# A change to a kernel

A Trainium2 kernel in Tile. Each change is traced through the code before it is run; then its result is given, and at the end why.

## The inputs

The reference program's inputs, by name, type and shape:

~~~text
x: float32 [16, 64, 64, 128]
L0_conv_wf0: float32 [128, 128]
L0_conv_uf0: float32 [128, 128]
L0_conv_bf0: float32 [128]
L0_conv_wf1: float32 [128, 128]
L0_conv_uf1: float32 [128, 128]
L0_conv_bf1: float32 [128]
L0_conv_wi: float32 [128, 128]
L0_conv_ui: float32 [128, 128]
L0_conv_bi: float32 [128]
L0_conv_wo: float32 [128, 128]
L0_conv_uo: float32 [128, 128]
L0_conv_bo: float32 [128]
L0_conv_wc: float32 [128, 128]
L0_conv_uc: float32 [128, 128]
L0_conv_bc: float32 [128]
L1_attn_gamma: float32 [128]
L1_attn_beta: float32 [128]
L1_attn_w_qkv: float32 [128, 384]
L1_attn_w_out: float32 [128, 128]
L1_attn_b_out: float32 [128]
L1_attn_conv_w: float32 [8, 1, 33, 1]
L1_ffn_W: float32 [128, 128]
L1_ffn_V: float32 [128, 128]
L1_ffn_gamma: float32 [128]
L1_ffn_beta: float32 [128]
~~~

## The kernel

This version passes the check below. Parts that the changes do not touch are left out, as marked.

~~~python
from contextlib import ExitStack
import concourse.bass as bass
import concourse.tile as tile
from concourse import bass_isa, mybir
from concourse.masks import make_identity
from concourse._compat import with_exitstack
F32 = mybir.dt.float32
AF = mybir.ActivationFunctionType
ALU = mybir.AluOpType
AX = mybir.AxisListType
PSUM = bass.MemoryType.PSUM
DRAM = bass.MemoryType.DRAM
P = 128
EPS = 1e-5
def inv_std(nc, pool, out, var, mhalf, tag):
    p, n = var.shape
    ve = pool.tile([P, n], F32, tag=f"{tag}_ve", name=f"{tag}_ve")
    nc.gpsimd.tensor_scalar(ve[:p], var, EPS, None, ALU.add)
    nc.gpsimd.tensor_tensor(out, ve[:p], mhalf[:p, :n], ALU.pow)
def group_stats(nc, tc, x, ident, mhalf, gmean, grstd):
    B, D0, D1, F = x.shape
    N = D0 * D1
    K = N // P
    GS = 4
    with ExitStack() as ctx:
        cp = ctx.enter_context(tc.tile_pool(name="gs_c", bufs=1))
        ld = ctx.enter_context(tc.tile_pool(name="gs_ld", bufs=3))
        sp = ctx.enter_context(tc.tile_pool(name="gs_s", bufs=2))
        ps = ctx.enter_context(tc.tile_pool(name="gs_ps", bufs=4, space=PSUM))
        ps1 = ctx.enter_context(tc.tile_pool(name="gs_ps1", bufs=1, space=PSUM))
        avg = cp.tile([P, P], F32, name="gs_avg")
# ... lines 32 to 37 left out
        mv = cp.tile([P, B, 2], F32, name="gs_mv")
        for b in range(B):
            xb = ld.tile([P, K, F], F32, tag="xb", name="gs_xb")
            nc.sync.dma_start(out=xb, in_=x[b].rearrange("i j f -> (i j) f").rearrange("(p k) f -> p k f", k=K))
            st = sp.tile([P, K // 4, 6], F32, tag="st", name="gs_st")
            for q in range(K // 4):
                tp = ps.tile([P, 4, P], F32, tag="tp", name="gs_tp")
                for k in range(4):
                    nc.tensor.transpose(tp[:, k, :], xb[:, 4 * q + k, :], ident)
                nc.vector.bn_stats(st[:, q, :], tp.rearrange("p k n -> p (k n)"))
            nc.vector.bn_aggr(mv[:, b, :], st.rearrange("p q s -> p (q s)"))
        mean = cp.tile([P, B], F32, name="gs_mean")
        nc.vector.tensor_copy(mean, mv[:, :, 0])
        mg = ps1.tile([P, B], F32, tag="mg", name="gs_mg")
        nc.tensor.matmul(mg, avg, mean, start=True, stop=True)
        nc.vector.tensor_copy(gmean, mg)
        dev = cp.tile([P, B], F32, name="gs_dev")
# ... lines 55 to 57 left out
        vg = ps1.tile([P, B], F32, tag="vg", name="gs_vg")
        nc.tensor.matmul(vg, avg, dev, start=True, stop=True)
        var = cp.tile([P, B], F32, name="gs_var")
        nc.vector.tensor_copy(var, vg)
        inv_std(nc, cp, grstd, var, mhalf, "gs")
def lstm_grid(nc, tc, x, w, u, bias, ident, mhalf, gmean, grstd, t1, acc):
    B, D0, D1, F = x.shape
    S = 2
    HB = B // S
    T = P // HB
    NC = D0 * HB
    KT = NC // P
    AHEAD = 5
    xv = x.rearrange("b i j f -> (i j) b f")
    tv = t1.rearrange("b n f -> n b f")
    with ExitStack() as ctx:
        cp = ctx.enter_context(tc.tile_pool(name="ls_c", bufs=1))
        ld = ctx.enter_context(tc.tile_pool(name="ls_ld", bufs=AHEAD + 4))
        wk = ctx.enter_context(tc.tile_pool(name="ls_wk", bufs=2))
        sm = ctx.enter_context(tc.tile_pool(name="ls_sm", bufs=4))
        ps_z = ctx.enter_context(tc.tile_pool(name="ls_psz", bufs=5, space=PSUM))
        ps_t = ctx.enter_context(tc.tile_pool(name="ls_pst", bufs=1, space=PSUM))
        wt, ut, bt = [], [], []
        for g in range(5):
            a = cp.tile([P, P], F32, name=f"ls_w{g}")
            nc.sync.dma_start(out=a, in_=w[g])
            wt.append(a)
            a = cp.tile([P, P], F32, name=f"ls_u{g}")
            nc.sync.dma_start(out=a, in_=u[g])
            ut.append(a)
            a = cp.tile([P, 1], F32, name=f"ls_b{g}")
            nc.sync.dma_start(out=a, in_=bias[g].rearrange("(p o) -> p o", o=1))
            bt.append(a)
        hs = [cp.tile([P, S, D0 + 1, HB], F32, name=f"ls_h{k}") for k in range(2)]
        cs = [cp.tile([P, S, D0 + 1, HB], F32, name=f"ls_cell{k}") for k in range(2)]
        for a in (*hs, *cs, acc):
            nc.vector.memset(a, 0.0)
        rows = [cp.tile([P, KT, 2 * F + 4], F32, name=f"ls_tt{k}") for k in range(7)]
# ... lines 96 to 99 left out
        def unit(t, d, s0, s1):
            v = Unit()
            v.t, v.d, v.s0, v.s1, v.ns = t, d, s0, s1, s1 - s0
            v.lo, v.hi = max(0, d - D1 + 1), min(d, D0 - 1) + 1
            v.n = v.hi - v.lo
            v.len = v.n * HB
# ... lines 106 to 109 left out
            whole = sum(r[2] == T for r in runs)
            v.parts = [(P, 0, whole)] if whole else []
            v.parts += [(runs[-1][2] * HB, whole, len(runs))] if whole < len(runs) else []
            def part(a, first):
                return a[:, s0:s1, first : first + v.n].rearrange("p s c b -> p s (c b)")
            hp, hn = hs[(d + 1) % 2], hs[d % 2]
            before, now = cs[(d + 1) % 2], cs[d % 2]
            v.hu, v.hl, v.ho = part(hp, v.lo), part(hp, v.lo + 1), part(hn, v.lo + 1)
            v.cu, v.cl, v.co = part(before, v.lo), part(before, v.lo + 1), part(now, v.lo + 1)
            v.tt = rows[t % len(rows)]
            v.z, v.a = {}, {}
            return v
        def view(v, a):
            return a[:, : v.cols].rearrange("p (s x) -> p s x", s=v.ns)
        def span(v, s, i, c):
            return slice((s - v.s0) * v.len + (i - v.lo) * HB, (s - v.s0) * v.len + (i - v.lo + c) * HB)
        def at(v, s, i, c):
            r = v.d + (D1 - 1) * i
            return slice(r, r + (D1 - 1) * (c - 1) + 1, D1 - 1), slice(s * HB, s * HB + HB)
        def norm(v, a):
            return a[:, v.s0 * HB : v.s1 * HB].rearrange("p (s b) -> p s b", b=HB)[:, :, None, :].to_broadcast([P, v.ns, v.n, HB])
        def load(v):
            v.xt = ld.tile([P, KT, F], F32, tag="xt", name="ls_xt")
            for k, s, i, c in v.tiles:
                nc.sync.dma_start(out=v.xt[: c * HB, k, :], in_=xv[at(v, s, i, c)])
        def enter(v):
            xp = ps_t.tile([P, NC], F32, tag="xp", name="ls_xp")
            for k, s, i, c in v.tiles:
                q = c * HB
                nc.tensor.transpose(xp[:, span(v, s, i, c)], v.xt[:q, k, :], ident[:q, :q])
            v.xn = wk.tile([P, NC], F32, tag="xn", name="ls_xn", bufs=4)[:, : v.cols]
            a = v.xn.rearrange("p (s c b) -> p s c b", s=v.ns, b=HB)
            nc.vector.tensor_tensor(
                a, xp[:, : v.cols].rearrange("p (s c b) -> p s c b", s=v.ns, b=HB), norm(v, gmean), ALU.subtract
            )
            nc.gpsimd.tensor_tensor(a, a, norm(v, grstd), ALU.mult)
        def add_states(v):
            v.hsum = view(v, wk.tile([P, NC], F32, tag="hsum", name="ls_hsum"))
            nc.vector.tensor_add(v.hsum, v.hu, v.hl)
        def gate_x(v, g):
            v.z[g] = ps_z.tile([P, NC], F32, tag="z", name="ls_z")
            nc.tensor.matmul(v.z[g][:, : v.cols], wt[g], v.xn, start=True, stop=False)
        def gate_h(v, g):
            hin = (v.hu, v.hl)[g] if g < 2 else v.hsum
            nc.tensor.matmul(view(v, v.z[g]), ut[g], hin, start=False, stop=True)
            a = wk.tile([P, NC], F32, tag=f"g{g}", name=f"ls_g{g}", bufs=3)
            nc.scalar.activation(a[:, : v.cols], v.z[g][:, : v.cols], AF.Tanh if g == 4 else AF.Sigmoid, bias=bt[g])
            v.a[g] = view(v, a)
        def turn(v):
            hq = ps_t.tile([P, KT, P], F32, tag="hq", name="ls_hq")
            for k, s, i, c in v.tiles:
                q = c * HB
                j = (i - v.lo) * HB
                nc.tensor.transpose(hq[:q, k, :], v.ho[:, s - v.s0, j : j + q], ident)
            for q, k0, k1 in v.parts:
                nc.vector.tensor_add(v.tt[:q, k0:k1, 0:F], hq[:q, k0:k1, :], v.xt[:q, k0:k1, :])
        def measure(v):
            for k, s, i, c in v.tiles:
                q = c * HB
                st = sm.tile([P, 6], F32, tag="st", name="ls_st")
                nc.vector.bn_stats(st[:q], v.tt[:q, k, 0:F])
                nc.vector.bn_aggr(v.tt[:q, k, F : F + 2], st[:q])
        def factors(v):
            k = len(v.tiles)
            mean, var = v.tt[:, 0:k, F], v.tt[:, 0:k, F + 1]
            ve = sm.tile([P, 2, KT], F32, tag="ve", name="ls_ve")
            nc.gpsimd.tensor_scalar(ve[:, 0, :k], var, EPS, None, ALU.add)
            nc.gpsimd.tensor_scalar(ve[:, 1, :k], var, 1.0 + EPS, EPS * EPS, ALU.mult, ALU.add)
            nc.gpsimd.tensor_tensor(v.tt[:, 0:k, F + 2], ve[:, 0, :k], mhalf[:, :k], ALU.pow)
            nc.gpsimd.tensor_tensor(v.tt[:, 0:k, F + 3], ve[:, 1, :k], mhalf[:, :k], ALU.pow)
            v.nb = sm.tile([P, KT], F32, tag="nb", name="ls_nb")
            nc.gpsimd.tensor_tensor(v.nb[:, :k], mean, v.tt[:, 0:k, F + 3], ALU.mult)
            nc.gpsimd.tensor_scalar(v.nb[:, :k], v.nb[:, :k], -1.0, None, ALU.mult)
        def normalise(v):
            for k, s, i, c in v.tiles:
                q = c * HB
                nc.scalar.activation(
                    v.tt[:q, k, F + 4 :], v.tt[:q, k, 0:F], AF.Identity, bias=v.nb[:q, k : k + 1],
                    scale=v.tt[:q, k, F + 3 : F + 4],
                )
        def store(v):
            for k, s, i, c in v.tiles:
                nc.sync.dma_start(out=tv[at(v, s, i, c)], in_=v.tt[: c * HB, k, :])
        def collect(v):
            yq = ps_t.tile([P, NC], F32, tag="yq", name="ls_yq")
            for k, s, i, c in v.tiles:
                q = c * HB
                nc.tensor.transpose(yq[:, span(v, s, i, c)], v.tt[:q, k, F + 4 :], ident[:q, :q])
            ar = acc[:, v.lo : v.hi, v.s0 * HB : v.s1 * HB].rearrange("p c (s b) -> p s c b", b=HB)
            nc.vector.tensor_add(ar, ar, yq[:, : v.cols].rearrange("p (s c b) -> p s c b", s=v.ns, b=HB))
        units, ready = [], {-1: []}
        for d in range(D0 + D1 - 1):
            n = min(d, D0 - 1) + 1 - max(0, d - D1 + 1)
            halves = [(0, S)] if n * B <= NC else [(s, s + 1) for s in range(S)]
            last = [v for v in units if v.d == d - 1]
            for s0, s1 in halves:
                v = unit(len(units), d, s0, s1)
                units.append(v)
                t = max([p.t for p in last if p.s0 < s1 and s0 < p.s1], default=-1)
                ready.setdefault(t, []).append(v)
        def get(t):
            return units[t] if 0 <= t < len(units) else None
        def slot(t):
            v, p1, p2, p3, p4, after, nxt = (get(t + j) for j in (0, -1, -2, -3, -4, 1, 2))
            if far := get(t + AHEAD):
                load(far)
            if v:
                for g in (0, 1, 2, 4, 3):
# ... lines 218 to 247 left out
        ):
            for t in range(AHEAD):
                load(units[t])
            for t in range(2):
                enter(units[t])
# ... lines 253 to 258 left out
def column(nc, pool, vec, name):
    a = pool.tile([P, 1], F32, name=name)
    nc.sync.dma_start(out=a, in_=vec.rearrange("(p o) -> p o", o=1))
    return a
def head_mask(nc, pool, heads):
    mask = pool.tile([P, heads], F32, name="head_mask")
    nc.gpsimd.memset(mask, 1.0)
    dh = P // heads
    for base, sign in ((0, 1), (dh - 1, -1)):
        nc.gpsimd.affine_select(
            out=mask, in_=mask, compare_op=ALU.is_ge, fill=0.0, base=base,
            pattern=[[-dh * sign, heads]], channel_multiplier=sign,
        )
    return mask
def by_head(nc, pool, src, mask, name, bufs=None):
    heads, m = mask.shape[1], src.shape[1]
    a = pool.tile([P, heads, m], F32, tag=name, name=name, bufs=bufs)
    nc.gpsimd.tensor_tensor(
        a, src[:, None, :].to_broadcast([P, heads, m]), mask[:, :, None].to_broadcast([P, heads, m]), ALU.mult
    )
    return a
def landmarks(nc, tc, acc, gamma, beta, wqkv, mask, ident, ql, kl, pinvT):
    B, M = ql.shape[1:]
    H = mask.shape[1]
    NP = H // 2
    ITERS = 6
    GI = 2
    NG = B // GI
    GROUP = 4
    halves = [slice(0, M), slice(M, P)]
    with ExitStack() as ctx:
        cp = ctx.enter_context(tc.tile_pool(name="lm_c", bufs=1))
        wk = ctx.enter_context(tc.tile_pool(name="lm_wk", bufs=GROUP))
        ps = ctx.enter_context(tc.tile_pool(name="lm_ps", bufs=8, space=PSUM))
        def bank():
            return ps.tile([P, GI * NP, M], F32, tag="bank", name="lm_bank")
        def work(tag):
            return wk.tile([P, GI * NP, M], F32, tag=tag, name=f"lm_{tag}")
        gm = cp.tile([P, 1], F32, name="lm_gm")
        nc.vector.tensor_scalar(gm, gamma, 1.0 / M, None, ALU.mult)
        xl = cp.tile([P, M, B], F32, name="lm_xl")
        nc.vector.tensor_scalar(xl, acc, gm, beta, ALU.mult, ALU.add)
        step = 512 // B
        for w, (dst, scale) in enumerate(((ql, 0.25), (kl, 1.0))):
            for i in range(0, M, step):
                p = ps.tile([P, step, B], F32, tag="bank", name="lm_bank")
                nc.tensor.matmul(p, wqkv[:, w * P : (w + 1) * P], xl[:, i : i + step, :], start=True, stop=True)
                nc.scalar.activation(dst[:, :, i : i + step].rearrange("p b i -> p i b"), p, AF.Copy, scale=scale)
        eye = cp.tile([P, M], F32, name="lm_eye")
        nc.vector.tensor_add(eye, ident[:, 0:M], ident[:, M:P])
        eyes = []
        for v in (7.0, 15.0, 13.0):
            t = cp.tile([P, GI * NP, M], F32, name=f"lm_eye{int(v)}")
            nc.vector.tensor_scalar(t, eye[:, None, :].to_broadcast([P, GI * NP, M]), v, None, ALU.mult)
            eyes.append(t)
        def each(f):
            for m in range(GI * NP):
                for r in halves:
                    f(m, r)
        def turned(a):
            p = bank()
            each(lambda m, r: nc.tensor.matmul(p[r, m, :], a[r, m, :], eye[r, :], start=True, stop=True))
            return p
        def products(lhsT, rhs):
            p = bank()
            each(lambda m, r: nc.tensor.matmul(p[r, m, :], lhsT[r, m, :], rhs[r, m, :], start=True, stop=True))
            return p
        X = cp.tile([P, NG, GI * NP, M], F32, name="lm_x")
        XT = cp.tile([P, NG, GI * NP, M], F32, name="lm_xt")
        sums = cp.tile([P, 2, NG, GI * NP], F32, name="lm_sums")
        for k in range(NG):
            s = bank()
            for g in range(GI):
                b = k * GI + g
                qm = by_head(nc, wk, ql[:, b, :], mask, "lm_qm")
                for n in range(NP):
                    nc.tensor.matmul(s[:, g * NP + n, :], qm[:, 2 * n : 2 * n + 2, :], kl[:, b, :], start=True, stop=True)
            mx = wk.tile([P, GI * NP], F32, tag="mx", name="lm_mx")
            nc.vector.tensor_reduce(mx, s, AX.X, ALU.max)
            e = work("e")
            nc.vector.tensor_tensor(e, s, mx[:, :, None].to_broadcast([P, GI * NP, M]), ALU.subtract)
            nc.scalar.activation(e, e, AF.Exp)
            nc.vector.tensor_reduce(mx, e, AX.X, ALU.add)
            nc.vector.reciprocal(mx, mx)
            nc.vector.tensor_tensor(X[:, k], e, mx[:, :, None].to_broadcast([P, GI * NP, M]), ALU.mult)
            nc.scalar.copy(XT[:, k], turned(X[:, k]))
            nc.vector.tensor_reduce(sums[:, 0, k], X[:, k], AX.X, ALU.add, apply_absolute_value=True)
            nc.vector.tensor_reduce(sums[:, 1, k], XT[:, k], AX.X, ALU.add, apply_absolute_value=True)
        top = cp.tile([P, 2], F32, name="lm_top")
        nc.vector.tensor_reduce(top, sums.rearrange("p s b n -> p s (b n)"), AX.X, ALU.max)
        nc.gpsimd.partition_all_reduce(top, top, P, bass_isa.ReduceOp.max)
        z_scale = cp.tile([P, 1], F32, name="lm_zscale")
        nc.vector.tensor_mul(z_scale, top[:, 0:1], top[:, 1:2])
        nc.vector.reciprocal(z_scale, z_scale)
        def eye_minus(i, p, tag):
            a = work(tag)
            nc.vector.scalar_tensor_tensor(
                a.rearrange("p n m -> p (n m)"), p.rearrange("p n m -> p (n m)"), -1.0,
                eyes[i].rearrange("p n m -> p (n m)"), ALU.mult, ALU.add,
            )
            return a
        for k0 in range(0, NG, GROUP):
            ks = range(k0, min(k0 + GROUP, NG))
            z, zT = {}, {}
            for k in ks:
# ... lines 364 to 366 left out
            for it in range(ITERS):
# ... lines 368 to 381 left out
                for k in ks:
                    if it + 1 < ITERS:
                        t = turned(zT[k])
                        z[k] = work("z")
                        nc.vector.tensor_copy(z[k], t)
                    else:
                        for g in range(GI):
                            nc.sync.dma_start(
                                out=pinvT[k * GI + g],
                                in_=zT[k][:, g * NP : (g + 1) * NP, :].rearrange("p n m -> p (n m)"),
                            )
def conv_bands(nc, tc, conv_w, dram, ident, bands, edges):
    H, _, KS, _ = conv_w.shape
    E = edges.shape[2]
    row = H * 3 * P
    with ExitStack() as ctx:
        sp = ctx.enter_context(tc.tile_pool(name="cb_s", bufs=1))
        ps = ctx.enter_context(tc.tile_pool(name="cb_ps", bufs=2, space=PSUM))
        flat = dram.tile([P * (row + 1)], F32, name="cb_flat")
        zero = sp.tile([P, row + 1], F32, name="cb_zero")
        nc.vector.memset(zero, 0.0)
        nc.sync.dma_start(out=flat.rearrange("(m c) -> m c", m=P), in_=zero)
        first = P - KS // 2
        nc.sync.dma_start(
            out=flat.rearrange("(m c) -> m c", m=P)[:, :row].rearrange("m (h c) -> m h c", h=H)[:, :, first : first + KS],
            in_=conv_w.rearrange("h a k c -> (a c) h k").to_broadcast([P, H, KS]),
        )
        tm = sp.tile([P, H, 3, P], F32, name="cb_tm")
        nc.sync.dma_start(out=tm.rearrange("m h s p -> m (h s p)"), in_=flat[: P * row].rearrange("(m c) -> m c", m=P))
        for h in range(H):
            t = ps.tile([P, 3, P], F32, tag="t", name="cb_t")
# ... lines 413 to 417 left out
def attention(nc, tc, t1, gamma, beta, wqkv, w_out, b_out, conv_w, ffn_w, mask, ident, mhalf, dram, ql, kl, pinvT, t2, wx, wx_stats):
    B, N, _ = t1.shape
    F = P
    H = mask.shape[1]
    M = kl.shape[2]
    DH = F // H
    K = N // P
    C = 4
    Q = K // C
    NP = H // 2
    E = W2 = 2 * DH
    GC = C * P
    BF = mybir.dt.bfloat16
    with ExitStack() as ctx:
        cp = ctx.enter_context(tc.tile_pool(name="at_c", bufs=1))
        bands = cp.tile([P, H, P], F32, name="bands")
        edges = cp.tile([P, H, E], F32, name="edges")
        conv_bands(nc, tc, conv_w, dram, ident, bands, edges)
        big = ctx.enter_context(tc.tile_pool(name="at_big", bufs=2))
        wk = ctx.enter_context(tc.tile_pool(name="at_wk", bufs=1))
        sm = ctx.enter_context(tc.tile_pool(name="at_sm", bufs=2))
        ps_q = ctx.enter_context(tc.tile_pool(name="at_psq", bufs=3, space=PSUM))
        ps_s = ctx.enter_context(tc.tile_pool(name="at_pss", bufs=2, space=PSUM))
        def twin():
            return ps_q.tile([P, 2, GC], F32, tag="twin", name="at_twin")
        def bank(shape):
            return ps_s.tile(shape, F32, tag="bank", name="at_bank")
        wo = cp.tile([P, F], F32, name="at_wo")
        nc.sync.dma_start(out=wo, in_=w_out)
        bo = cp.tile([P, F], F32, name="at_bo")
        nc.sync.dma_start(out=bo, in_=b_out.rearrange("(o f) -> o f", o=1).to_broadcast([P, F]))
        wf = cp.tile([P, P], F32, name="at_wf")
        nc.sync.dma_start(out=wf, in_=ffn_w)
        t = bank([P, C, P])
        nc.tensor.transpose(t[:, 0, :], wf, ident)
        wfT = cp.tile([P, P], F32, name="at_wfT")
        nc.vector.tensor_copy(wfT, t[:, 0, :])
        ones = cp.tile([P, W2], F32, name="at_ones")
        nc.vector.memset(ones, 1.0)
        ones_b = cp.tile([P, P], BF, name="at_onesb")
        nc.vector.memset(ones_b, 1.0)
        nth = cp.tile([P, 3], F32, name="at_nth")
        nc.vector.tensor_reduce(nth, ident.rearrange("p (n s) -> p s n", n=NP)[:, 0:3, :], AX.X, ALU.add)
        minus = cp.tile([P, 2, M], F32, name="at_minus")
        nc.vector.tensor_scalar(minus, nth[:, 0:2, None].to_broadcast([P, 2, M]), -1.0, None, ALU.mult)
        heads = cp.tile([P, 2, DH], F32, name="at_heads")
# ... lines 464 to 466 left out
        vs = [cp.tile([P, H, K, DH], F32, name=f"at_vh{k}") for k in range(2)]
        R = cp.tile([P, K, H, DH], F32, name="at_R")
        split = cp.tile([P, NP, W2], F32, name="at_split")
        nc.vector.memset(split, 0.0)
        tops, avs = [], []
        for k in range(2):
            a = cp.tile([P, NP, W2, C], F32, name=f"at_top{k}")
            nc.vector.memset(a, 0.0)
            tops.append(a)
            a = cp.tile([P, NP, 2, DH], F32, name=f"at_av{k}")
            nc.vector.memset(a, 0.0)
            avs.append(a)
        def quarter(n):
            return slice(n * W2, (n + 1) * W2)
        class Image:
            pass
        class Group:
            pass
        def prepare(b):
            im = Image()
            im.b = b
            im.VH = vs[b % 2]
            im.groups = []
            for g in range(Q):
                gr = Group()
                gr.im, gr.g = im, g
                gr.tiles, gr.cols = slice(C * g, C * g + C), slice(g * GC, (g + 1) * GC)
                im.groups.append(gr)
            return im
        def projected(im):
            im.qm = by_head(nc, wk, ql[:, im.b, :], mask, "at_qm", 2).rearrange("p h m -> p (h m)")
            im.mxq = sm.tile([P, NP, Q], F32, tag="mxq", name="at_mxq")
        def attended(im):
            im.km = by_head(nc, wk, kl[:, im.b, :], mask, "at_km", 2).rearrange("p h m -> p (h m)")
            im.PB = wk.tile([P, NP, M], F32, tag="pb", name="at_pb")
            nc.sync.dma_start(out=im.PB.rearrange("p n m -> p (n m)"), in_=pinvT[im.b])
        def load(gr):
            gr.xh = wk.tile([P, C, F], F32, tag="xh", name="at_xh", bufs=3)
            nc.sync.dma_start(out=gr.xh, in_=t1[gr.im.b, gr.cols, F + 4 :].rearrange("(k p) f -> p k f", p=P))
        def load_sum(gr):
            gr.T = wk.tile([P, C, F + 4], F32, tag="T", name="at_T", bufs=3)
            nc.sync.dma_start(out=gr.T, in_=t1[gr.im.b, gr.cols, 0 : F + 4].rearrange("(k p) f -> p k f", p=P))
        def carry(gr):
            T, x = gr.T, gr.T[:, :, 0:F]
            nb = sm.tile([P, 2, C], F32, tag="nb", name="at_nb")
            nc.gpsimd.tensor_tensor(nb[:, 1], T[:, :, F], T[:, :, F + 2], ALU.mult)
            nc.gpsimd.tensor_scalar(nb[:, 0], T[:, :, F + 2], 1.0, None, ALU.add)
            for c in range(C):
                nc.gpsimd.tensor_scalar(
                    x[:, c, :], x[:, c, :], nb[:, 0, c : c + 1], nb[:, 1, c : c + 1], ALU.mult, ALU.subtract
                )
            nc.gpsimd.tensor_tensor(x, x, bo[:, None, :].to_broadcast([P, C, F]), ALU.add)
        def turn(gr):
            p = bank([P, C, P])
            for c in range(C):
                nc.tensor.transpose(p[:, c, :], gr.xh[:, c, :], ident)
            gr.xT = wk.tile([P, GC], F32, tag="xT", name="at_xT")
            nc.scalar.activation(gr.xT, p.rearrange("p c n -> p (c n)"), AF.Identity, bias=beta, scale=gamma)
        def project_keys(gr):
            p = bank([P, GC])
            nc.tensor.matmul(p, wqkv[:, P : 2 * P], gr.xT, start=True, stop=True)
            gr.KT = big.tile([P, GC], F32, tag="KT", name="at_KT", bufs=Q + 1)
            nc.scalar.copy(gr.KT, p)
        def project_queries(gr):
            p = bank([P, GC])
            nc.tensor.matmul(p, wqkv[:, 0:P], gr.xT, start=True, stop=True)
            gr.QT = big.tile([P, GC], F32, tag="QT", name="at_QT", bufs=2 * Q + 1)
            nc.scalar.mul(gr.QT, p, 0.25)
        def project_values(gr):
            p = bank([P, C, F])
            for c in range(C):
                nc.tensor.matmul(p[:, c], gr.xT[:, c * P : (c + 1) * P], wqkv[:, 2 * P : 3 * P], start=True, stop=True)
            gr.V = big.tile([P, C, F], F32, tag="V", name="at_v", bufs=Q + 1)
            nc.scalar.copy(gr.V, p)
            nc.scalar.copy(gr.im.VH[:, :, gr.tiles, :].rearrange("p h k d -> p k h d"), p.rearrange("p k (h d) -> p k h d", h=H))
        def greatest(gr):
            s = [twin(), twin()]
            for n in range(NP):
                nc.tensor.matmul(
                    s[n // 2][:, n % 2], gr.im.qm[quarter(n), n * P : (n + 1) * P], gr.KT[quarter(n)], start=True, stop=True
                )
            for i in range(2):
                nc.vector.tensor_reduce(gr.im.mxq[:, 2 * i : 2 * i + 2, gr.g], s[i], AX.X, ALU.max)
        def shift(im):
            mx = sm.tile([P, NP], F32, tag="mx", name="at_mx")
            nc.vector.tensor_reduce(mx, im.mxq, AX.X, ALU.max)
            part = sm.tile([P, NP], BF, tag="part", name="at_part")
            nc.vector.tensor_scalar(part, mx, -1.0, None, ALU.mult)
            nc.vector.tensor_copy(split[:, :, 0], part)
            nc.vector.scalar_tensor_tensor(mx, mx, -1.0, split[:, :, 0], ALU.mult, ALU.subtract)
            part = sm.tile([P, NP], BF, tag="part", name="at_part")
            nc.vector.tensor_copy(part, mx)
            nc.vector.tensor_copy(split[:, :, 1], part)
            nc.vector.tensor_tensor(split[:, :, 2], mx, split[:, :, 1], ALU.subtract)
        def turn_shift(im):
            p = bank([P, P])
            nc.tensor.transpose(p, split.rearrange("p n s -> p (n s)"), ident)
            im.minus = wk.tile([P, P], BF, tag="minus", name="at_minus3")
            nc.scalar.copy(im.minus, p)
            im.sums = sm.tile([P, P], F32, tag="sums", name="at_sums")
            im.total = wk.tile([P, NP, P], F32, tag="total", name="at_total")
        def weigh(gr):
# ... lines 569 to 581 left out
            gr.e = wk.tile([P, NP, C, P], F32, tag="e", name="at_e")
            gr.s = s
        def weights(gr, i):
            nc.scalar.activation(
                gr.e[:, 2 * i : 2 * i + 2].rearrange("p n c m -> p (n c m)"), gr.s[i].rearrange("p n m -> p (n m)"), AF.Exp
            )
        def values(gr):
# ... lines 589 to 596 left out
            if gr.g == 0:
                nc.vector.tensor_copy(im.sums, p)
            else:
                nc.vector.tensor_tensor(im.sums, p, im.sums, ALU.add)
        def add_weights(gr):
            e, total = gr.e, gr.im.total
            if gr.g == 0:
                nc.gpsimd.tensor_tensor(total, e[:, :, 0, :], e[:, :, 1, :], ALU.add)
            for c in range(0 if gr.g else 2, C):
                nc.gpsimd.tensor_tensor(total, total, e[:, :, c, :], ALU.add)
        def convolve(im, half, pair, js=(0, 1)):
# ... lines 608 to 611 left out
            for j in js:
                h = 2 * pair + j
                vh = im.VH[:, h]
                nc.tensor.matmul(cv[:, j], bands[:, h, :], vh[:, lo:hi], start=True, stop=True)
                first, last = slice(0, E), slice(P - E, P)
                for rows, tok, d in ((last, first, -1), (first, last, 1)):
                    a, z = max(lo, -d), min(hi, K - d)
                    nc.tensor.matmul(
                        cv[tok, j, a - lo : z - lo], edges[rows, h, :], vh[rows, a + d : z + d],
# ... lines 621 to 624 left out
        def gather(im):
# ... lines 626 to 630 left out
            rs = sm.tile([P, NP], F32, tag="rs", name="at_rs")
            nc.vector.reciprocal(rs, at[:, 1, :].rearrange("p (n c) -> p n c", n=NP)[:, :, 0])
            for j in range(2):
                rows = slice(j * M, (j + 1) * M)
                nc.vector.tensor_tensor(
                    im.AV[rows, :, j, :], at[rows, 0, :].rearrange("p (n j d) -> p n j d", n=NP, j=2)[:, :, j, :],
                    rs[rows, :, None].to_broadcast([M, NP, DH]), ALU.mult,
                )
        def combine(im):
            p = bank([P, NP, W2])
            for n in range(NP):
                for j in range(2):
                    r = slice(j * M, (j + 1) * M)
                    nc.tensor.matmul(p[r, n], im.PB[r, n, :], im.AV[r, n], start=True, stop=True)
            im.G = wk.tile([P, NP, W2], F32, tag="G", name="at_G", bufs=2)
            nc.vector.tensor_copy(im.G, p)
        def compare(gr):
            s = [twin(), twin()]
            for c in range(C):
                for n in range(NP):
                    nc.tensor.matmul(
                        s[n // 2][:, n % 2, c * P : (c + 1) * P], gr.QT[quarter(n), c * P : (c + 1) * P],
                        gr.im.km[quarter(n), n * P : (n + 1) * P], start=True, stop=True,
                    )
            gr.top = tops[gr.g % 2]
            gr.s = s
        def topmost(gr, i):
            nc.vector.tensor_reduce(
                gr.top[:, 2 * i : 2 * i + 2, 0:2, :].rearrange("p n j c -> p n c j"),
                gr.s[i].rearrange("p n (c j m) -> p n c j m", c=C, j=2), AX.X, ALU.max,
            )
        def turn_top(gr):
            p = bank([P, C, P])
            for c in range(C):
                nc.tensor.transpose(p[:, c, :], gr.top[:, :, :, c].rearrange("p n s -> p (n s)"), ident)
            gr.tT = wk.tile([P, GC], F32, tag="topT", name="at_topT")
            nc.scalar.copy(gr.tT, p.rearrange("p c n -> p (c n)"))
        def soften(gr):
# ... lines 669 to 676 left out
            gr.eT = wk.tile([P, NP, GC], F32, tag="eT", name="at_eT", bufs=1)
# ... lines 678 to 681 left out
        def attend(gr):
# ... lines 683 to 688 left out
            dT = wk.tile([P, GC // 32, 2, DH], F32, tag="dT", name="at_dT", bufs=1)
            nc.vector.transpose(dT.rearrange("p t j d -> p (t j d)"), den)
            rT = sm.tile([P, GC // 32, 2], F32, tag="rT", name="at_rT")
            nc.vector.reciprocal(rT, dT[:, :, :, 0])
            rd = wk.tile([P, GC // 32, 2, DH], F32, tag="dT", name="at_rd", bufs=1).rearrange("p t j d -> p (t j d)")
            nc.vector.transpose(rd, rT[:, :, :, None].to_broadcast([P, GC // 32, 2, DH]))
            gr.oT = wk.tile([P, GC], F32, tag="oT", name="at_oT", bufs=2)
            nc.vector.tensor_tensor(gr.oT, o, rd, ALU.mult)
        def add_convolved(gr):
            p = gr.den.rearrange("p (c n) -> p c n", c=C)
            for c in range(C):
                nc.tensor.transpose(p[:, c, :], R[:, C * gr.g + c].rearrange("p h d -> p (h d)"), ident)
            nc.vector.tensor_tensor(gr.oT, p.rearrange("p c n -> p (c n)"), gr.oT, ALU.add)
        def output(gr):
            p = bank([P, C, F])
            for c in range(C):
                nc.tensor.matmul(p[:, c, :], gr.oT[:, c * P : (c + 1) * P], wo, start=True, stop=True)
            gr.u = wk.tile([P, C, F], F32, tag="u", name="at_u", bufs=2)
            nc.vector.tensor_tensor(gr.u, p, gr.T[:, :, 0:F], ALU.add)
            nc.sync.dma_start(out=t2[gr.im.b, gr.cols, :].rearrange("(k p) f -> p k f", p=P), in_=gr.u)
        def measure(gr):
            mu = sm.tile([P, C, 2], F32, tag="mu", name="at_mu")
            for c in range(C):
                st = sm.tile([P, 6], F32, tag="st", name="at_st")
                nc.vector.bn_stats(st, gr.u[:, c, :])
                nc.vector.bn_aggr(mu[:, c, :], st)
            gr.r3 = r3 = sm.tile([P, C], F32, tag="r3", name="at_r3")
            inv_std(nc, sm, r3, mu[:, :, 1], mhalf, "at3")
            gr.nb = nb = sm.tile([P, C], F32, tag="nb3", name="at_nb3")
            nc.gpsimd.tensor_tensor(nb, mu[:, :, 0], r3, ALU.mult)
            nc.gpsimd.tensor_scalar(nb, nb, -1.0, None, ALU.mult)
        def normalise(gr):
            gr.z = wk.tile([P, C, F], F32, tag="z", name="at_z")
            for c in range(C):
                nc.scalar.activation(
                    gr.z[:, c, :], gr.u[:, c, :], AF.Identity, bias=gr.nb[:, c : c + 1], scale=gr.r3[:, c : c + 1]
                )
        def turn_output(gr):
            p = bank([P, C, P])
            for c in range(C):
                nc.tensor.transpose(p[:, c, :], gr.z[:, c, :], ident)
            gr.zT = wk.tile([P, GC], F32, tag="zT", name="at_zT", bufs=1)
            nc.scalar.copy(gr.zT, p.rearrange("p c n -> p (c n)"))
        def feed(gr):
            p = bank([P, GC])
            nc.tensor.matmul(p, wfT, gr.zT, start=True, stop=True)
            nc.vector.bn_stats(wx_stats[:, gr.im.b * Q + gr.g, :], p)
            fx = wk.tile([P, GC], F32, tag="fx", name="at_fx", bufs=1)
            nc.scalar.copy(fx, p)
            nc.sync.dma_start(out=wx[gr.im.b, :, gr.cols], in_=fx)
        images = {b: prepare(b) for b in range(B)}
        def group(s):
            b, g = divmod(s, Q)
            return images[b].groups[g] if b in images else None
        def step(s):
            b, q = divmod(s, Q)
            new, mid, cur, prev = group(s), group(s - Q), group(s - 2 * Q), group(s - 2 * Q - 1)
            conv = (images.get(b - 2), 1, q) if q < Q // 2 else (images.get(b - 1), 0, q - Q // 2)
            early = q == Q // 2 - 1
            if cur:
# ... lines 749 to 756 left out
            if cur:
                topmost(cur, 1)
            if mid and q == 0:
                turn_shift(mid.im)
            if conv[0] and early:
                convolve(*conv)
            if new:
                project_queries(new)
                project_values(new)
            if prev:
                output(prev)
            if cur and q == 0:
                gather(cur.im)
            if prev:
# ... lines 771 to 776 left out
            if mid:
                weights(mid, 1)
                add_weights(mid)
            if conv[0] and not early:
                convolve(*conv, (0,))
            if new:
                greatest(new)
                if q == Q - 1:
                    shift(new.im)
            if prev:
                normalise(prev)
            if conv[0] and not early:
                convolve(*conv, (1,))
            if cur and q == 0:
                combine(cur.im)
            if cur:
                soften(cur)
            if mid:
                values(mid)
            if prev:
                turn_output(prev)
            if after := group(s + 1):
                turn(after)
            if cur:
                attend(cur)
            if prev:
                feed(prev)
            if q == Q - 1:
                if b + 1 in images:
                    projected(images[b + 1])
                if b - 1 in images:
                    attended(images[b - 1])
            if after := group(s + 3):
                load(after)
            if after := group(s + 2 - 2 * Q):
                load_sum(after)
        with tc.manual_schedule(
            engines={mybir.EngineType.PE, mybir.EngineType.DVE, mybir.EngineType.Activation, mybir.EngineType.Pool}
        ):
            projected(images[0])
            for g in range(3):
                load(group(g))
            turn(group(0))
            for s in range(Q * (B + 2) + 1):
                step(s)
def recurrence(nc, tc, wx, wx_stats, t2, ffn_v, gamma, beta, ident, mhalf, out):
    B, H, N = wx.shape
    CH = P
    L = N // CH
    S = 8
    NB = L // S
    GI = 2
    LANES = 4
    WARM = 12
    AGREE = 2.0 ** -18
    NG = B // GI
    STEPS = WARM + L
    APART = STEPS // LANES
    with ExitStack() as ctx:
        cp = ctx.enter_context(tc.tile_pool(name="rc_c", bufs=1))
        vT = cp.tile([P, P], F32, name="rc_vT")
        scale = cp.tile([P, 1], F32, name="rc_scale")
        shift = cp.tile([P, 1], F32, name="rc_shift")
        res = cp.tile([P, NG], F32, name="rc_res")
        with ExitStack() as fast:
            wp = fast.enter_context(tc.tile_pool(name="rc_wp", bufs=LANES + 1))
            tp = fast.enter_context(tc.tile_pool(name="rc_tp", bufs=3))
            st = fast.enter_context(tc.tile_pool(name="rc_st", bufs=LANES))
            ps_z = fast.enter_context(tc.tile_pool(name="rc_psz", bufs=4, space=PSUM))
            ps_t = fast.enter_context(tc.tile_pool(name="rc_pst", bufs=4, space=PSUM))
            v = cp.tile([P, P], F32, name="rc_v")
            nc.sync.dma_start(out=v, in_=ffn_v)
            vp = ps_t.tile([P, 4, P], F32, tag="t", name="rc_t")
            nc.tensor.transpose(vp[:, 0, :], v, ident)
            nc.vector.tensor_copy(vT, vp[:, 0, :])
            mv = cp.tile([P, 2], F32, name="rc_mv")
            nc.vector.bn_aggr(mv, wx_stats.rearrange("p c s -> p (c s)"))
            inv_std(nc, cp, scale, mv[:, 1:2], mhalf, "rc")
            nc.vector.tensor_mul(scale, scale, gamma)
            nc.vector.tensor_mul(shift, mv[:, 0:1], scale)
            nc.vector.tensor_sub(shift, beta, shift)
            class Group:
                pass
            def load(g):
                gr = Group()
                gr.g = g
                gr.images = slice(g * GI, (g + 1) * GI)
                gr.w = wp.tile([P, GI, CH, L], F32, tag="w", name="rc_w")
                for i in range(GI):
                    nc.sync.dma_start(out=gr.w[:, i].rearrange("p c l -> p (c l)"), in_=wx[g * GI + i])
                gr.tt = {}
                return gr
            def rows(a, gr, k):
                return a[gr.images].rearrange("b (c l) f -> c b l f", l=L)[:, :, k * S : (k + 1) * S, :]
            def load_sum(gr, k):
                gr.tt[k] = tp.tile([P, GI, S, H], F32, tag="tt", name="rc_tt")
                nc.sync.dma_start(out=gr.tt[k], in_=rows(t2, gr, k))
            def begin(gr):
                gr.a = st.tile([P, GI, CH], F32, tag="a", name="rc_a")
                gr.b = st.tile([P, GI, CH], F32, tag="b", name="rc_b")
                gr.y0 = st.tile([P, GI, CH], F32, tag="y0", name="rc_y0")
                for t in (gr.a, gr.b, gr.y0):
                    nc.vector.memset(t[:, :, 0:1], 0.0)
                gr.last = None
            def product(gr):
                gr.z = None
                if gr.last is not None:
                    gr.z = ps_z.tile([P, GI, CH], F32, tag="z", name="rc_z")
                    nc.tensor.matmul(gr.z, vT, gr.last, start=True, stop=True)
            def state(gr, n):
                if n < WARM:
                    w, z = gr.w[:, :, 0 : CH - 1, L - WARM + n], slice(1, CH)
                    gr.last = gr.y0 if n == WARM - 1 else (gr.a, gr.b)[n % 2]
                    y = gr.last[:, :, 1:CH]
                else:
                    w, z = gr.w[:, :, :, n - WARM], slice(0, CH)
                    gr.last = y = w
                if gr.z is None:
                    nc.scalar.activation(y, w, AF.Sigmoid, bias=shift, scale=scale)
                else:
                    nc.vector.scalar_tensor_tensor(y, w, scale, gr.z[:, :, z], ALU.mult, ALU.add)
                    nc.scalar.activation(y, y, AF.Sigmoid, bias=shift)
            def turn(gr, s):
                yp = ps_t.tile([P, GI, 2, P], F32, tag="t", name="rc_t")
                for i in range(GI):
                    for j in range(2):
                        nc.tensor.transpose(yp[:, i, j, :], gr.w[:, i, :, s + j], ident)
                k, r = divmod(s, S)
                tt = gr.tt[k][:, :, r : r + 2, :]
                nc.vector.tensor_add(tt, yp, tt)
                if r == S - 2:
                    nc.sync.dma_start(out=rows(out, gr, k), in_=gr.tt[k])
            def check(gr):
                d = gr.a[:, :, 1:CH]
                nc.vector.tensor_sub(d, gr.y0[:, :, 1:CH], gr.last[:, :, 0 : CH - 1])
                nc.vector.tensor_reduce(res[:, gr.g : gr.g + 1], d, AX.XY, ALU.max, apply_absolute_value=True)
            starts = [APART * (g % LANES) + (STEPS + 1) * (g // LANES) for g in range(NG)]
            groups, loaded = {}, 0
            with tc.manual_schedule(
                engines={mybir.EngineType.PE, mybir.EngineType.DVE, mybir.EngineType.Activation, mybir.EngineType.Pool}
            ):
                for t in range(max(starts) + STEPS + 1):
                    while loaded < NG and starts[loaded] - APART <= t:
                        groups[loaded] = load(loaded)
                        loaded += 1
                    live = [(groups[g], t - starts[g]) for g in range(NG) if 0 <= t - starts[g] <= STEPS]
                    for gr, n in live:
                        if n == 0:
                            begin(gr)
                        if n < STEPS:
                            product(gr)
                    for gr, n in live:
                        if n < STEPS:
                            state(gr, n)
                    for gr, n in live:
                        s = n - WARM
                        if s + S // 2 >= 0 and (s + S // 2) % S == 0 and (s + S // 2) // S < NB:
                            load_sum(gr, (s + S // 2) // S)
                        if s > 0 and s % 2 == 0:
                            turn(gr, s - 2)
                        if n == STEPS:
                            check(gr)
        worst = cp.tile([P, 1], F32, name="rc_worst")
        nc.vector.tensor_reduce(worst, res, AX.X, ALU.max)
        nc.gpsimd.partition_all_reduce(worst, worst, P, bass_isa.ReduceOp.max)
        flag = cp.tile([P, 1], mybir.dt.int32, name="rc_flag")
        nc.vector.tensor_scalar(flag, worst, AGREE, None, ALU.is_gt)
        again = nc.values_load(flag[0:1, 0:1], min_val=0, max_val=1)
        with tc.If(again != 0):
            in_order(nc, tc, wx, t2, vT, scale, shift, ident, out)
def in_order(nc, tc, wx, t2, vT, scale, shift, ident, out):
    B, H, N = wx.shape
    SB = 512 // B
    with ExitStack() as ctx:
        cp = ctx.enter_context(tc.tile_pool(name="io_c", bufs=1))
        ld = ctx.enter_context(tc.tile_pool(name="io_ld", bufs=1))
        wk = ctx.enter_context(tc.tile_pool(name="io_wk", bufs=1))
        ps_z = ctx.enter_context(tc.tile_pool(name="io_psz", bufs=4, space=PSUM))
        ps_t = ctx.enter_context(tc.tile_pool(name="io_pst", bufs=2, space=PSUM))
        state = cp.tile([P, B], F32, name="io_state")
        nc.vector.memset(state, 0.0)
        with tc.For_i(0, N, P) as n0:
            wt = ld.tile([P, B, P], F32, tag="wt", name="io_wt")
            nc.gpsimd.dma_start(out=wt, in_=wx[:, :, bass.ds(n0, P)].rearrange("b h t -> h b t"))
            tt = ld.tile([P, B, H], F32, tag="tt", name="io_tt")
            nc.gpsimd.dma_start(out=tt, in_=t2[:, bass.ds(n0, P), :].rearrange("b t f -> t b f"))
            ws = wk.tile([P, P, B], F32, tag="ws", name="io_ws")
            nc.gpsimd.tensor_scalar(ws, wt.rearrange("p b t -> p t b"), scale, shift, ALU.mult, ALU.add)
            ys = wk.tile([P, P, B], F32, tag="ys", name="io_ys")
            last = state
            for s in range(0, P, SB):
                z = ps_z.tile([P, SB, B], F32, tag="z", name="io_z")
                nc.tensor.matmul(z, ident, ws[:, s : s + SB, :], start=True, stop=True)
                for t in range(SB):
                    nc.tensor.matmul(z[:, t, :], vT, last, start=False, stop=True, skip_group_check=True)
                    last = ys[:, s + t, :]
                    nc.scalar.activation(last, z[:, t, :], AF.Sigmoid)
            nc.vector.tensor_copy(state, last)
            for b in range(0, B, 4):
                yp = ps_t.tile([P, 4, P], F32, tag="t", name="io_t")
                for k in range(4):
                    nc.tensor.transpose(yp[:, k, :], ys[:, :, b + k], ident)
                nc.vector.tensor_add(tt[:, b : b + 4, :], yp, tt[:, b : b + 4, :])
            nc.gpsimd.dma_start(out=out[:, bass.ds(n0, P), :].rearrange("b t f -> t b f"), in_=tt)
GATES = ("f0", "f1", "i", "o", "c")
_INS = (
# ... lines 983 to 987 left out
_OUTS = [((16, 64, 64, 128), "float32")]
@with_exitstack
def kernel_body(ctx: ExitStack, tc: tile.TileContext, ins: dict, out: bass.AP):
# ... lines 991 to 993 left out
    N = D0 * D1
    HEADS = ins["L1_attn_conv_w"].shape[0]
    const = ctx.enter_context(tc.tile_pool(name="const", bufs=1))
    dram = ctx.enter_context(tc.tile_pool(name="scratch", bufs=1, space=DRAM))
    ident = const.tile([P, P], F32, name="ident")
    make_identity(nc, ident)
    mhalf = const.tile([P, 32], F32, name="mhalf")
    nc.gpsimd.memset(mhalf, -0.5)
    mask = head_mask(nc, const, HEADS)
    wqkv = const.tile([P, 3 * P], F32, name="wqkv")
    nc.sync.dma_start(out=wqkv, in_=ins["L1_attn_w_qkv"])
    gamma, beta, fgamma, fbeta = (
        column(nc, const, ins[f"L1_{k}"], k) for k in ("attn_gamma", "attn_beta", "ffn_gamma", "ffn_beta")
    )
    t1 = dram.tile([B, N, 2 * F + 4], F32, name="t1")
    t2 = dram.tile([B, N, F], F32, name="t2")
    wx = dram.tile([B, P, N], F32, name="wx")
    pinvT = dram.tile([B, P, HEADS // 2 * D0], F32, name="pinvT")
    wx_stats = const.tile([P, B * N // 512, 6], F32, name="wx_stats")
    with tc.tile_pool(name="lmk", bufs=1) as lmk:
        ql = lmk.tile([P, B, D0], F32, name="ql")
        kl = lmk.tile([P, B, D0], F32, name="kl")
        with tc.tile_pool(name="first", bufs=1) as first:
            acc = first.tile([P, D0, B], F32, name="acc")
            gmean = first.tile([P, B], F32, name="gmean")
            grstd = first.tile([P, B], F32, name="grstd")
# ... lines 1020 to 1023 left out
        attention(
            nc, tc, t1, gamma, beta, wqkv, ins["L1_attn_w_out"], ins["L1_attn_b_out"], ins["L1_attn_conv_w"],
            ins["L1_ffn_W"], mask, ident, mhalf, dram, ql, kl, pinvT, t2, wx, wx_stats,
        )
    recurrence(
        nc, tc, wx, wx_stats, t2, ins["L1_ffn_V"], fgamma, fbeta, ident, mhalf, out.rearrange("b i j f -> b (i j) f")
    )
def kernel(**inputs):
# ... lines 1032 to 1036 left out
    for name in _INS:
        a = _np.ascontiguousarray(inputs[name])
        arrays[f"in_{name}_dram"] = a
        args[name] = nc.dram_tensor(f"in_{name}_dram", a.shape, mybir.dt.from_np(a.dtype), kind="ExternalInput").ap()
    outs = [
        nc.dram_tensor(f"out_{i}_dram", shape, mybir.dt.from_np(_np.dtype(dtype)), kind="ExternalOutput").ap()
# ... lines 1043 to 1049 left out
~~~

## The check

Each version is built for the chip and then run in the instruction-level simulator with its race detector on. The run must end, and the outputs must be finite and agree with the reference within bounds. A version can fail by a data race, a semaphore race, a deadlock, NaN or inf, wrong values, a read of memory that it has not written, or a refusal by the build. The simulator fills memory that was never written with NaN and refuses most reads of bytes that still belong to an earlier tile. Tile gives a tile its slot at its first write; tiles of one tag take their slots in the order in which the code first writes them, while other ready work may be reordered; a deadlock over slots is found when the kernel is built.

## Change 1, to the kernel above

~~~diff
--- before.py
+++ after.py
@@ -823,15 +823,17 @@
     B, H, N = wx.shape
     CH = P
     L = N // CH
-    S = 8
+    S = 4
+    AHEAD = 3
     NB = L // S
     GI = 2
     LANES = 4
+    PARTS = 8
     WARM = 12
     AGREE = 2.0 ** -18
     NG = B // GI
     STEPS = WARM + L
-    APART = STEPS // LANES
+    APART = 9
     with ExitStack() as ctx:
         cp = ctx.enter_context(tc.tile_pool(name="rc_c", bufs=1))
         vT = cp.tile([P, P], F32, name="rc_vT")
@@ -840,8 +842,8 @@
         res = cp.tile([P, NG], F32, name="rc_res")
         with ExitStack() as fast:
             wp = fast.enter_context(tc.tile_pool(name="rc_wp", bufs=LANES + 1))
-            tp = fast.enter_context(tc.tile_pool(name="rc_tp", bufs=3))
-            st = fast.enter_context(tc.tile_pool(name="rc_st", bufs=LANES))
+            tp = fast.enter_context(tc.tile_pool(name="rc_tp", bufs=8))
+            st = fast.enter_context(tc.tile_pool(name="rc_st", bufs=2))
             ps_z = fast.enter_context(tc.tile_pool(name="rc_psz", bufs=4, space=PSUM))
             ps_t = fast.enter_context(tc.tile_pool(name="rc_pst", bufs=4, space=PSUM))
             v = cp.tile([P, P], F32, name="rc_v")
@@ -857,15 +859,17 @@
             nc.vector.tensor_sub(shift, beta, shift)
             class Group:
                 pass
-            def load(g):
+            def place(g):
                 gr = Group()
                 gr.g = g
                 gr.images = slice(g * GI, (g + 1) * GI)
                 gr.w = wp.tile([P, GI, CH, L], F32, tag="w", name="rc_w")
-                for i in range(GI):
-                    nc.sync.dma_start(out=gr.w[:, i].rearrange("p c l -> p (c l)"), in_=wx[g * GI + i])
                 gr.tt = {}
                 return gr
+            def load_part(gr, n):
+                i, k = divmod(n, PARTS // GI)
+                part = slice(k * N * GI // PARTS, (k + 1) * N * GI // PARTS)
+                nc.sync.dma_start(out=gr.w[:, i].rearrange("p c l -> p (c l)")[:, part], in_=wx[gr.g * GI + i, :, part])
             def rows(a, gr, k):
                 return a[gr.images].rearrange("b (c l) f -> c b l f", l=L)[:, :, k * S : (k + 1) * S, :]
             def load_sum(gr, k):
@@ -874,7 +878,7 @@
             def begin(gr):
                 gr.a = st.tile([P, GI, CH], F32, tag="a", name="rc_a")
                 gr.b = st.tile([P, GI, CH], F32, tag="b", name="rc_b")
-                gr.y0 = st.tile([P, GI, CH], F32, tag="y0", name="rc_y0")
+                gr.y0 = st.tile([P, GI, CH], F32, tag="y0", name="rc_y0", bufs=LANES)
                 for t in (gr.a, gr.b, gr.y0):
                     nc.vector.memset(t[:, :, 0:1], 0.0)
                 gr.last = None
@@ -907,18 +911,22 @@
                 if r == S - 2:
                     nc.sync.dma_start(out=rows(out, gr, k), in_=gr.tt[k])
             def check(gr):
-                d = gr.a[:, :, 1:CH]
+                d = st.tile([P, GI, CH - 1], F32, tag="d", name="rc_d", bufs=1)
                 nc.vector.tensor_sub(d, gr.y0[:, :, 1:CH], gr.last[:, :, 0 : CH - 1])
                 nc.vector.tensor_reduce(res[:, gr.g : gr.g + 1], d, AX.XY, ALU.max, apply_absolute_value=True)
             starts = [APART * (g % LANES) + (STEPS + 1) * (g // LANES) for g in range(NG)]
-            groups, loaded = {}, 0
+            due = [starts[g - LANES - 1] + STEPS + 1 if g > LANES else starts[g] - 2 * APART for g in range(NG)]
+            groups = {}
             with tc.manual_schedule(
                 engines={mybir.EngineType.PE, mybir.EngineType.DVE, mybir.EngineType.Activation, mybir.EngineType.Pool}
             ):
                 for t in range(max(starts) + STEPS + 1):
-                    while loaded < NG and starts[loaded] - APART <= t:
-                        groups[loaded] = load(loaded)
-                        loaded += 1
+                    for g in range(NG):
+                        if t == max(due[g], 0):
+                            groups[g] = place(g)
+                        for n in range(PARTS):
+                            if t == max(due[g] + n, 0):
+                                load_part(groups[g], n)
                     live = [(groups[g], t - starts[g]) for g in range(NG) if 0 <= t - starts[g] <= STEPS]
                     for gr, n in live:
                         if n == 0:
@@ -930,8 +938,8 @@
                             state(gr, n)
                     for gr, n in live:
                         s = n - WARM
-                        if s + S // 2 >= 0 and (s + S // 2) % S == 0 and (s + S // 2) // S < NB:
-                            load_sum(gr, (s + S // 2) // S)
+                        if s + AHEAD >= 0 and (s + AHEAD) % S == 0 and (s + AHEAD) // S < NB:
+                            load_sum(gr, (s + AHEAD) // S)
                         if s > 0 and s % 2 == 0:
                             turn(gr, s - 2)
                         if n == STEPS:
~~~

### Trace

1. Hunks in order.
- Constants: `S = 4`, `AHEAD = 3`, `PARTS = 8`, `APART = 9`; these touch the row blocks of `tt`, the loads of `w` and the starts of the groups.
- Pools: tag `tt` gets 8 slots of half the old size; `a` and `b` get 2.
- `load` splits into `place` and `load_part`: eight DMAs per `w` tile.
- `y0` gets `bufs=LANES`.
- `check` uses a new tile `d`, one slot, instead of `gr.a`.
- `due` replaces the `while loaded` loop.
- `load_sum` is timed by `AHEAD`.

2. Numbers: the output shape gives B=16 and N=4096, so L=32, NG=8, NB=8, STEPS=44. `starts` is 0, 9, 18, 27, 45, 54, 63, 72. `due` for g up to 4 is -18, -9, 0, 9, 27; for g=5, 6, 7 it is 0+45=45, 54, 63. The loop runs t=0..116, so every due time is reached and each group is placed once.

3. Do the eight parts cover `w`? `divmod(n, 4)` gives i=0 for n=0..3 and i=1 for n=4..7. `part` is k*4096*2//8 = k*1024 up to (k+1)*1024, with k=0..3, so both images are covered in full. Both sides are [128, 1024], and token order (c l) matches the old whole copy.

4. Are all parts issued before the first read? State n=0 reads `gr.w[:, :, 0 : CH - 1, L - WARM + n]`, which spans every part. g0 and g1 have all of `due+n` at or below -2, so all their parts issue at t=0, ahead of the `live` line. g2 loads at 0..7 and starts at 18. g3 loads at 9..16 and starts at 27. g4 loads at 27..34 and starts at 45. g5 loads at 45..52 and starts at 54; g6 at 54..61 for 63; g7 at 63..70 for 72. In code order each write precedes the reads, and Tile waits on the DMAs.

5. Is a `w` slot still in use when it is taken? Five slots serve g0..g4. g5 takes g0's, whose last uses are `turn(gr, 30)` and `check` at t=44; part 0 comes at t=45. g1 ends at 53 and g6 is due at 54; g2 ends at 62 and g7 is due at 63. The holders being waited on finish on PE and DVE, and do not need a sync DMA behind the waiting one except ordinary `tt` loads, which come earlier in the code. Parts 1..7 follow part 0 on the same issuing queue, behind the wait that part 0 carries. First writes keep the order g0..g7.

6. `a` and `b` with two slots: state uses them for n=0..10, and n=11 writes `y0`. The last read of either is `product` at n=11. g0 is done with them at t=11; g1 takes the second pair at t=9; g2 takes g0's at t=18. g3 at 27 follows g1's last read at 20, and the later starts are at least 9 apart. `check` no longer reads `gr.a`, so nothing extends that life. Column 0 is cleared by `begin` and columns 1..127 are written at n=0 or n=1 before `product` reads the whole tile.

7. `y0`: it is held from `begin` to `check`, 45 steps. g4 begins at 45 after g0's check at 44; g5 at 54 after 53; g6 at 63 after 62; g7 at 72 after 71. Four slots are enough.

8. PSUM: live groups at t=44 are g0..g3; at 45 they are g1..g4; at 54 they are g2..g5. There are never more than four, so `z` needs at most four banks before the states drain them. A `turn` tile is 512 fp32, one bank, in 4 slots. The total remains 8 banks.

9. `tt`: loads occur when (s+3)%4==0: k=0 at s=-3 (n=9), k=1 at s=1, and k=7 at s=25. k=8 is refused by `< NB`. Turns of block k come at s=4k+2 and 4k+4, and r==2 stores at the latter. The last is s=32, which gives `turn(gr, 30)`: k=7, r=2, stored. Is a third block ever held? k=0 spans s=-3..4, k=1 spans 1..8, k=2 begins at 5. Each group holds at most two, four groups hold eight, and there are 8 slots. The load that reuses a slot comes at least one t after the store that frees it, so the sync queue does not meet its own later work.

10. In-place updates: warm steps read columns 20..31 of chunks 0..126; column n-12 is overwritten only from n=12, after the last warm read. `turn` reads columns s and s+1 already computed. `check` reads column 31 through `gr.last` at n=44. The smaller `APART` changes no arithmetic within a group.

11. `d` is [P, 2, 127], written by `tensor_sub` and read by `tensor_reduce`, both on DVE and in SBUF. Every element is written before the reduce. The Trainium skill warns that program order alone does not make such a read safe; Tile inserts the semaphore. One slot suffices, since the next `check` follows in DVE order. All eight columns of `res` are written.

12. Space, in bytes per partition. `w`: 5*32768=163840. `tt`: 8*4096=32768. `st`: a 2048, b 2048, y0 4096, d 1016 padded to 1024, giving 9216. Sum 205824. `const`: 512+128+32+1536+4*32+3072=5408. `rc_c`: 512+512 and seven small tiles at 32, giving 1248. Total 212480. The Trainium skill's SBUF page puts the usable size at about 208 KiB, which leaves a few hundred bytes.

13. Does that suffice? The attention phase of the passing code gives a comparison: with `const` 5408, `ql` and `kl` 8192, `at_c` about 63008, `at_big` 71680, `at_wk` 61888 and `at_sm` about 2112, its printed tiles alone reach about 212288. Lines of `weigh`, `values`, `soften` and `attend` are left out and can only add to that. The limit is therefore at least close to the new total, and 212480 stays below about 212,800. The code around this phase also has left-out lines; nothing printed puts more into this phase.

14. Shapes of `rows`: `k * S : (k + 1) * S` with S=4 gives [128, 2, 4, 128] on both sides, and (l f) is contiguous in DRAM. `tt[:, :, r : r + 2, :]` matches `yp` as [P, 2, 2, 128]. `t2` and `wx` are DRAM tiles, so their earlier writes are tracked.

15. Weighing: no fault was met. The riskiest new accesses are the `tt` load into the eighth slot, closed by the store at s=4k+4 before the load at s=4k+5, and the reuse of `w` at `due`, closed by `starts[g - LANES - 1] + STEPS + 1`. The narrow point is the space total, with a few hundred bytes left. The forecast is that the version passes, with a refusal for space as the remaining risk.

Verdict before the run: it passes the check (chance of passing: 86 in 100).

### Result

The version passed the check. It also gave the right result on a Trainium2 chip.

## Why change 1 passed

A near version deadlocked:

~~~text
DeadlockException: Deadlock detected!
Tile rc_w_49511 (needed by I-49512, InstDMACopy from kernel.py::866) is waiting for a slot of tag 'w' of pool 'rc_wp' (bufs=5); all of that tag's slots are held by rc_w_48733, rc_w_48736, rc_w_48739, rc_w_48783, rc_w_49037.
Tile rc_tt_49261 (needed by I-49262, InstDMACopy from kernel.py::873) is waiting for a slot of tag 'tt' of pool 'rc_tp' (bufs=3); all of that tag's slots are held by rc_tt_49171, rc_tt_49201, rc_tt_49231.
If the tiles on a line above must be live at the same time, raise bufs= for their tag or give some of them another tag.
  line 1046, in kernel: with tile.TileContext(nc) as tc:
~~~

From that version to this one (the hunks that bear on the fault; 3 others are left out):

~~~diff
--- before.py
+++ after.py
@@ -824,8 +824,10 @@
     CH = P
     L = N // CH
-    S = 8
+    S = 4
+    AHEAD = 3
     NB = L // S
     GI = 2
     LANES = 4
+    PARTS = 8
     WARM = 12
     AGREE = 2.0 ** -18
@@ -841,6 +843,6 @@
         with ExitStack() as fast:
             wp = fast.enter_context(tc.tile_pool(name="rc_wp", bufs=LANES + 1))
-            tp = fast.enter_context(tc.tile_pool(name="rc_tp", bufs=3))
-            st = fast.enter_context(tc.tile_pool(name="rc_st", bufs=LANES))
+            tp = fast.enter_context(tc.tile_pool(name="rc_tp", bufs=8))
+            st = fast.enter_context(tc.tile_pool(name="rc_st", bufs=2))
             ps_z = fast.enter_context(tc.tile_pool(name="rc_psz", bufs=4, space=PSUM))
             ps_t = fast.enter_context(tc.tile_pool(name="rc_pst", bufs=4, space=PSUM))
@@ -932,6 +939,6 @@
                     for gr, n in live:
                         s = n - WARM
-                        if s + S // 2 >= 0 and (s + S // 2) % S == 0 and (s + S // 2) // S < NB:
-                            load_sum(gr, (s + S // 2) // S)
+                        if s + AHEAD >= 0 and (s + AHEAD) % S == 0 and (s + AHEAD) // S < NB:
+                            load_sum(gr, (s + AHEAD) // S)
                         if s > 0 and s % 2 == 0:
                             turn(gr, s - 2)
~~~

The easiest place to break is the supply of `tt` slots. In code order a group's block k is loaded at s=4k-3, and its last use is the store after `turn` at s=4k+4. A group therefore holds at most two blocks, and `for t in ...` has at most four live groups. That makes eight, and `bufs=8` in `rc_tp` covers it.

The near version already had the groups 9 apart, with `S = 8` and three slots. Counting its loop by hand, g3's first block is requested at t=35. The slots then go to g0's last block, g1's third and g2's second, which are freed after turns at t=44, 45 and 46. But g3's own first `turn` stands at t=41. PE and DVE keep code order under `manual_schedule`, so that turn waits for its `tt`, and the turns that would free a slot stand behind it. The message shows this: one `rc_tt` wanted, three held. The `rc_w` line is likely a consequence: g5 wants a sixth tile while g0 cannot finish.

The kernel before the change also had three slots, but its groups were 11 apart. There g3's first turn stands at t=47, after g0's last block is freed at t=44. The deciding rule comes from the message and the stated slot rules, applied to the loop.

The trace in hindsight. The forecast was right. Step 9 decided it: two blocks per group, four groups, eight slots, with block k+2 requested at s=4k+5 after the store at s=4k+4. Steps 5, 6 and 7 close `w`, `a`/`b` and `y0` in the same way, and their times recount correctly.



The total of 212480 in step 12 recounts. The build settles the space doubt raised there. Step 12 took `const` from code that is only partly printed. The trace did not work out that the closer `APART` is what makes the old three slots fail; its count of eight covers that risk all the same.

To carry over. When pipelined groups are moved closer together under a fixed engine order, list each load, first use and freeing turn by time across all live groups. Check that no group's first use stands ahead of the turn that must free its slot.
